# Combine phase of a four-layer residual kernel: semaphores of the expert-row gathers and layout of the receptance weight

A Trainium2 kernel in raw Bass, reviewed for correctness before it was run.

## The reference

~~~python
import numpy as np
import jax
import jax.numpy as jnp
def _softmax(x, axis=-1):
    return jax.nn.softmax(x, axis=axis)
def _gelu(x):
    return jax.nn.gelu(x, approximate=True)
def _silu(x):
    return jax.nn.silu(x)
def _sigmoid(x):
    return jax.nn.sigmoid(x)
def _layernorm(x, axis=-1, eps=1e-05):
    m = jnp.mean(x, axis=axis, keepdims=True)
    v = jnp.var(x, axis=axis, keepdims=True)
    return (x - m) / jnp.sqrt(v + eps)
def _scatter_add(tgt, idx, src, axis=0):
    return tgt.at[idx].add(src)
def _segment_sum(src, seg, n):
    return jax.ops.segment_sum(src, seg, n)
kernel_name = 'mk_cond_resid_d4_seqx_r2_cf53df'
def setup_inputs(seed: int=0):
    np.random.seed(seed)
    _w = jnp.asarray
    def _rec_inputs():
        import jax
        import jax.numpy as jnp
        _rk = jax.random.key(seed)
        x = -1.528e-05 + 0.9999 * jax.random.normal(jax.random.fold_in(_rk, 1), (2, 2048, 512), jnp.float32)
        _lenS = 2048 - jax.random.randint(jax.random.fold_in(_rk, 7), (2,), 0, max(1, 2048 // 4) + 1, jnp.int32)
        _lenS2 = 2048 - jax.random.randint(jax.random.fold_in(_rk, 8), (2,), 0, max(1, 2048 // 4) + 1, jnp.int32)
        cond_1024 = -0.00608245 + 1.00131 * jax.random.normal(jax.random.fold_in(_rk, 11), (2, 512), jnp.float32)
        itok_BxS_2_50255 = jax.random.randint(jax.random.fold_in(_rk, 12), (2, 2048), 2, 25128, jnp.int32)
        return (x, cond_1024, itok_BxS_2_50255)
    x, cond_1024, itok_BxS_2_50255 = _rec_inputs()
    def _L0_cond_setup():
        import jax, jax.numpy as jnp
        import numpy as np
        LATENT = 512
        key = jax.random.key(seed)
        k1, k2, k3, k4 = jax.random.split(key, 4)
        B, T, D = (64, 256, LATENT)
        h_t = jax.random.normal(k1, (B, D), dtype=jnp.float32)
        z = jax.random.normal(k2, (B, T, D), dtype=jnp.float32)
        bound = 1.0 / np.sqrt(2 * D)
        W = jax.random.uniform(k3, (D, 2 * D), minval=-bound, maxval=bound, dtype=jnp.float32)
        b = jax.random.uniform(k4, (D,), minval=-bound, maxval=bound, dtype=jnp.float32)
        alpha = jnp.full((D,), 0.1, dtype=jnp.float32)
        return {'h_t': h_t, 'z': z, 'W': W, 'b': b, 'alpha': alpha}
    _L0_cond_all = _L0_cond_setup()
    _L0_cond_in = {k: v for k, v in _L0_cond_all.items() if k in ('W', 'b', 'alpha')}
    del _L0_cond_all
    def _L1_cond_setup():
        import jax, jax.numpy as jnp
        import numpy as np
        HASH_PRIME = 5099
        MIN_CAPACITY = 4
        key = jax.random.key(seed)
        ks = jax.random.split(key, 8)
        B, T, D, F, E = (8, 1024, 512, 1024, 16)
        return {'x': jax.random.normal(ks[0], (B, T, D), dtype=jnp.float32), 'token_ids': jax.random.randint(ks[1], (B, T), 0, 50257, dtype=jnp.int32), 'shift_state': jax.random.normal(ks[2], (B, D), dtype=jnp.float32), 'time_maa_k': jax.random.uniform(ks[3], (D,), dtype=jnp.float32), 'time_maa_r': jax.random.uniform(ks[4], (D,), dtype=jnp.float32), 'w_recept': jax.random.normal(ks[5], (D, D), dtype=jnp.float32) * 0.02, 'w_key': jax.random.normal(ks[6], (E, D, F), dtype=jnp.float32) * 0.02, 'w_value': jax.random.normal(ks[7], (E, F, D), dtype=jnp.float32) * 0.02}
    _L1_cond_all = _L1_cond_setup()
    _L1_cond_in = {k: v for k, v in _L1_cond_all.items() if k in ('time_maa_k', 'time_maa_r', 'w_recept', 'w_key', 'w_value')}
    del _L1_cond_all
    def _L2_cond_setup():
        import jax, jax.numpy as jnp
        import numpy as np
        B, T, D_IN, V_IN, E = (64, 128, 512, 512, 512)
        key = jax.random.key(seed)
        ks = jax.random.split(key, 16)
        s = 0.01
        return {'video': jax.random.normal(ks[0], (B, V_IN), jnp.float32), 'seq': jax.random.normal(ks[1], (B, T, D_IN), jnp.float32), 'W_z': jax.random.normal(ks[2], (D_IN, E), jnp.float32) * s, 'U_z': jax.random.normal(ks[3], (E, E), jnp.float32) * s, 'C_z': jax.random.normal(ks[4], (V_IN, E), jnp.float32) * s, 'b_z': jnp.zeros((E,), jnp.float32), 'W_r': jax.random.normal(ks[5], (D_IN, E), jnp.float32) * s, 'U_r': jax.random.normal(ks[6], (E, E), jnp.float32) * s, 'C_r': jax.random.normal(ks[7], (V_IN, E), jnp.float32) * s, 'b_r': jnp.zeros((E,), jnp.float32), 'W': jax.random.normal(ks[8], (D_IN, E), jnp.float32) * s, 'U': jax.random.normal(ks[9], (E, E), jnp.float32) * s, 'C': jax.random.normal(ks[10], (V_IN, E), jnp.float32) * s, 'b': jnp.zeros((E,), jnp.float32)}
    _L2_cond_all = _L2_cond_setup()
    _L2_cond_in = {k: v for k, v in _L2_cond_all.items() if k in ('W_z', 'U_z', 'C_z', 'b_z', 'W_r', 'U_r', 'C_r', 'b_r', 'W', 'U', 'C', 'b')}
    del _L2_cond_all
    def _L3_cond_setup():
        import jax, jax.numpy as jnp
        import numpy as np
        B, T, D = (128, 32, 512)
        ADA, INTER, RANK = (512, 512, 8)
        LN_EPS = 1e-05
        def _layernorm(x, g, b):
            mu = jnp.mean(x, axis=-1, keepdims=True)
            var = jnp.var(x, axis=-1, keepdims=True)
            return (x - mu) * jax.lax.rsqrt(var + LN_EPS) * g + b
        key = jax.random.key(seed)
        ks = jax.random.split(key, 9)
        return {'x': jax.random.normal(ks[0], (B, T, D), dtype=jnp.float32), 'ada_emb': jax.random.normal(ks[1], (B, ADA), dtype=jnp.float32), 'base_layer': jax.random.normal(ks[2], (D, D), dtype=jnp.float32), 'w1': jax.random.normal(ks[3], (ADA, INTER), dtype=jnp.float32) * 0.02, 'b1': jnp.zeros((INTER,), dtype=jnp.float32), 'w2': jax.random.normal(ks[4], (INTER, 2 * D * RANK), dtype=jnp.float32) * 0.02, 'b2': jnp.zeros((2 * D * RANK,), dtype=jnp.float32), 'ln_g': jnp.ones((ADA,), dtype=jnp.float32), 'ln_b': jnp.zeros((ADA,), dtype=jnp.float32)}
    _L3_cond_all = _L3_cond_setup()
    _L3_cond_in = {k: v for k, v in _L3_cond_all.items() if k in ('base_layer', 'w1', 'b1', 'w2', 'b2', 'ln_g', 'ln_b')}
    del _L3_cond_all
    return {'x': x, 'cond_1024': cond_1024, 'itok_BxS_2_50255': itok_BxS_2_50255, 'L0_cond_W': _L0_cond_in['W'], 'L0_cond_b': _L0_cond_in['b'], 'L0_cond_alpha': _L0_cond_in['alpha'], 'L1_cond_time_maa_k': _L1_cond_in['time_maa_k'], 'L1_cond_time_maa_r': _L1_cond_in['time_maa_r'], 'L1_cond_w_recept': _L1_cond_in['w_recept'], 'L1_cond_w_key': _L1_cond_in['w_key'], 'L1_cond_w_value': _L1_cond_in['w_value'], 'L2_cond_W_z': _L2_cond_in['W_z'], 'L2_cond_U_z': _L2_cond_in['U_z'], 'L2_cond_C_z': _L2_cond_in['C_z'], 'L2_cond_b_z': _L2_cond_in['b_z'], 'L2_cond_W_r': _L2_cond_in['W_r'], 'L2_cond_U_r': _L2_cond_in['U_r'], 'L2_cond_C_r': _L2_cond_in['C_r'], 'L2_cond_b_r': _L2_cond_in['b_r'], 'L2_cond_W': _L2_cond_in['W'], 'L2_cond_U': _L2_cond_in['U'], 'L2_cond_C': _L2_cond_in['C'], 'L2_cond_b': _L2_cond_in['b'], 'L3_cond_base_layer': _L3_cond_in['base_layer'], 'L3_cond_w1': _L3_cond_in['w1'], 'L3_cond_b1': _L3_cond_in['b1'], 'L3_cond_w2': _L3_cond_in['w2'], 'L3_cond_b2': _L3_cond_in['b2'], 'L3_cond_ln_g': _L3_cond_in['ln_g'], 'L3_cond_ln_b': _L3_cond_in['ln_b']}
def reference(x, cond_1024, itok_BxS_2_50255, L0_cond_W, L0_cond_b, L0_cond_alpha, L1_cond_time_maa_k, L1_cond_time_maa_r, L1_cond_w_recept, L1_cond_w_key, L1_cond_w_value, L2_cond_W_z, L2_cond_U_z, L2_cond_C_z, L2_cond_b_z, L2_cond_W_r, L2_cond_U_r, L2_cond_C_r, L2_cond_b_r, L2_cond_W, L2_cond_U, L2_cond_C, L2_cond_b, L3_cond_base_layer, L3_cond_w1, L3_cond_b1, L3_cond_w2, L3_cond_b2, L3_cond_ln_g, L3_cond_ln_b):
    import jax
    import jax.numpy as jnp
    def _L0_cond_ref(h_t, z, W, b, alpha):
        import jax, jax.numpy as jnp
        import numpy as np
        LATENT = 512
        D = h_t.shape[-1]
        Wh = W[:, :D]
        Wz = W[:, D:]
        leak = 1.0 - alpha
        def step(h, z_t):
            gate = jax.nn.sigmoid(h @ Wh.T + z_t @ Wz.T + b)
            h_new = jnp.tanh(h * leak + gate * z_t)
            return (h_new, h_new)
        _, hs = jax.lax.scan(step, h_t, jnp.swapaxes(z, 0, 1))
        return jnp.swapaxes(hs, 0, 1)
    def _L1_cond_ref(x, token_ids, shift_state, time_maa_k, time_maa_r, w_recept, w_key, w_value):
        import jax, jax.numpy as jnp
        import numpy as np
        HASH_PRIME = 5099
        MIN_CAPACITY = 4
        B, T, D = x.shape
        E = w_key.shape[0]
        N = B * T
        C = max(MIN_CAPACITY, N // E)
        xprev = jnp.concatenate([shift_state[:, None, :], x[:, :-1]], axis=1)
        dxprev = xprev - x
        xk = x + dxprev * time_maa_k
        xr = x + dxprev * time_maa_r
        e_idx = token_ids.reshape(N).astype(jnp.int32) * HASH_PRIME % E
        onehot = (e_idx[:, None] == jnp.arange(E, dtype=jnp.int32)[None, :]).astype(jnp.int32)
        pos = jnp.take_along_axis(jnp.cumsum(onehot, axis=0), e_idx[:, None], axis=1)[:, 0] - 1
        keep = pos < C
        slot = jnp.where(keep, e_idx * C + pos, E * C)
        xk_flat = xk.reshape(N, D)
        buf = jnp.zeros((E * C + 1, D), dtype=x.dtype).at[slot].set(xk_flat)
        expert_in = buf[:E * C].reshape(E, C, D)
        h = jnp.square(jax.nn.relu(jnp.einsum('ecd,edf->ecf', expert_in, w_key)))
        expert_out = jnp.einsum('ecf,efd->ecd', h, w_value)
        out_pad = jnp.concatenate([expert_out.reshape(E * C, D), jnp.zeros((1, D), dtype=x.dtype)], axis=0)
        y = out_pad[slot].reshape(B, T, D)
        r = jax.nn.sigmoid(jnp.einsum('btd,ed->bte', xr, w_recept))
        return r * y
    def _L2_cond_ref(video, seq, W_z, U_z, C_z, b_z, W_r, U_r, C_r, b_r, W, U, C, b):
        import jax, jax.numpy as jnp
        import numpy as np
        B, T, D_IN, V_IN, E = (64, 128, 512, 512, 512)
        vz = video @ C_z + b_z
        vr = video @ C_r + b_r
        vh = video @ C + b
        xz = jnp.einsum('btd,de->bte', seq, W_z)
        xr = jnp.einsum('btd,de->bte', seq, W_r)
        xh = jnp.einsum('btd,de->bte', seq, W)
        def step(h, xs):
            xzt, xrt, xht = xs
            z = jax.nn.sigmoid(xzt + h @ U_z + vz)
            r = jax.nn.sigmoid(xrt + h @ U_r + vr)
            hh = jnp.tanh(xht + r * h @ U + vh)
            h_new = (1.0 - z) * h + z * hh
            return (h_new, h_new)
        h0 = jnp.zeros((seq.shape[0], U.shape[0]), seq.dtype)
        xs = (jnp.swapaxes(xz, 0, 1), jnp.swapaxes(xr, 0, 1), jnp.swapaxes(xh, 0, 1))
        _, out_t = jax.lax.scan(step, h0, xs)
        return jnp.swapaxes(out_t, 0, 1)
    def _L3_cond_ref(x, ada_emb, base_layer, w1, b1, w2, b2, ln_g, ln_b):
        import jax, jax.numpy as jnp
        import numpy as np
        B, T, D = (128, 32, 512)
        ADA, INTER, RANK = (512, 512, 8)
        LN_EPS = 1e-05
        def _layernorm(x, g, b):
            mu = jnp.mean(x, axis=-1, keepdims=True)
            var = jnp.var(x, axis=-1, keepdims=True)
            return (x - mu) * jax.lax.rsqrt(var + LN_EPS) * g + b
        b, t, d = x.shape
        ae = _layernorm(ada_emb, ln_g, ln_b)
        h = jax.nn.gelu(ae @ w1 + b1, approximate=False)
        xw = h @ w2 + b2
        x_a, x_b = jnp.split(xw, 2, axis=-1)
        x_a = x_a.reshape(b, d, RANK)
        x_b = x_b.reshape(b, d, RANK)
        layer = base_layer[None, :, :] + jnp.einsum('bdr,bkr->bdk', x_a, x_b)
        out = jnp.einsum('btc,bco->bto', x, layer)
        return x + out
    x = x + _L0_cond_ref(cond_1024, x, L0_cond_W, L0_cond_b, L0_cond_alpha)
    x = x + _L1_cond_ref(x, itok_BxS_2_50255, cond_1024, L1_cond_time_maa_k, L1_cond_time_maa_r, L1_cond_w_recept, L1_cond_w_key, L1_cond_w_value)
    x = x + _L2_cond_ref(cond_1024, x, L2_cond_W_z, L2_cond_U_z, L2_cond_C_z, L2_cond_b_z, L2_cond_W_r, L2_cond_U_r, L2_cond_C_r, L2_cond_b_r, L2_cond_W, L2_cond_U, L2_cond_C, L2_cond_b)
    x = x + _L3_cond_ref(x, cond_1024, L3_cond_base_layer, L3_cond_w1, L3_cond_b1, L3_cond_w2, L3_cond_b2, L3_cond_ln_g, L3_cond_ln_b)
    return x
_drawn_inputs = setup_inputs
def setup_inputs(seed=0):
    import zlib
    import numpy as np
    out = dict(_drawn_inputs(seed))
    spreads = {'L0_cond_alpha': (0.10000000149011612, 0.6),
     'L2_cond_b_z': (0.0, 0.8),
     'L2_cond_b_r': (0.0, 2.0),
     'L2_cond_b': (0.0, 0.1),
     'L3_cond_b1': (0.0, 0.502),
     'L3_cond_b2': (0.0, 0.1),
     'L3_cond_ln_g': (1.0, 0.6),
     'L3_cond_ln_b': (0.0, 0.8)}
    factors = {'L0_cond_b': 28.577,
     'L1_cond_time_maa_r': 6.711,
     'L1_cond_w_recept': 2.754,
     'L2_cond_W_z': 3.1,
     'L2_cond_U_z': 8.0,
     'L2_cond_C_z': 5.102,
     'L2_cond_W_r': 8.0,
     'L2_cond_U_r': 57.878,
     'L2_cond_C_r': 8.0,
     'L2_cond_U': 3.094}
    for name, (base, spread) in spreads.items():
        noise = np.random.default_rng([zlib.crc32(name.encode()), seed]).standard_normal(out[name].shape)
        drawn = base * np.exp(spread * noise) if base else spread * noise
        out[name] = jnp.asarray(drawn.astype(out[name].dtype))
    for name, factor in factors.items():
        out[name] = (out[name] * factor).astype(out[name].dtype)
    return out
~~~

## The kernel before

This version failed with a semaphore race:

~~~text
SemaphoreRace: PE (I-3276) waits for semaphore $158 g_gathered >= 16, which can be met by Pool (I-3360) (incremented it to 16) and also by Pool (I-3369) (incremented it to 64): on hardware the wait may pass after either.
~~~

Parts that the change does not touch are left out, as marked.

~~~python
import concourse.bass as bass
from concourse import mybir
from contextlib import ExitStack
F32 = mybir.dt.float32
BF16 = mybir.dt.bfloat16
I32 = mybir.dt.int32
ALU = mybir.AluOpType
ACT = mybir.ActivationFunctionType
AX_X = mybir.AxisListType.X
P = 128
B = 2
T = 2048
D = 512
NG = 4
KC = D // P
S = KC * B
TC = 256
NCH = T // TC
TOKC = TC * B
U = 32
HB = U // 2
NBLK = TC // U
E = 16
F = 1024
FC = F // P
CAP = B * T // E
SC = CAP // P
NTOK = B * T
NT = NTOK // P
TPC = TOKC // P
TH = TC // P
RANK = 8
LN_EPS = 1e-5
NPIECE = 2 * D * RANK // D
HASH = 5099 % E
# ... lines 36 to 39 left out
def turned(t):
    return t[:, 0:P].rearrange("p (c r) -> p c r", c=KC)[:, :, 0:B]
def wait_alone(k, engine, sem, value):
    engine.wait_ge(sem, value)
    engine.sem_inc(k.passed, 1)
def matvec(pe, bank, w, h):
# ... lines 46 to 51 left out
def chunk_steps(a, c, shift=1):
    return a[:, bass.ds(c * (TC * S) + shift * S, TC * S)].rearrange("p (t c b) -> p t c b", c=KC, b=B)
def conditioning(nc, k, dram):
    with ExitStack() as ctx:
        sb = lambda n, s, d=F32: ctx.enter_context(nc.sbuf_tensor(n, s, d))
        sem = lambda n: ctx.enter_context(nc.semaphore(n))
# ... lines 58 to 71 left out
        hid = sb("hidden", [P, S])
        loads, loads2, low_loaded = sem("c_loads"), sem("c_base"), sem("c_low")
        w2_in = [sem("c_w2_even"), sem("c_w2_odd")]
        xw_ps, xw_ready = sem("c_xw_ps"), sem("c_xw_ready")
        xw_out = [sem("c_xw_out_even"), sem("c_xw_out_odd")]
        v, pes, acts, lowps, lowuse = sem("c_dve"), sem("c_pe"), sem("c_act"), sem("c_lowps"), sem("c_lowuse")
        bank = k.banks
        block = ctx.enter_context(nc.Block())
        @block.sync
        def _(sp):
            sp.dma_start(k.A[:, 0:S], dram["cond"]).then_inc(loads, 16)
            sp.dma_start(lnb[:], dram["lnb"]).then_inc(loads, 16)
            sp.dma_start(k.bgru[:], dram["bgru"]).then_inc(loads, 16)
            sp.dma_start(w1[:], dram["w1"]).then_inc(loads, 16)
            for g in range(3):
                sp.dma_start(cw[:, g], dram["cg"][g]).then_inc(loads, 16)
            with sp.Fori(0, NPIECE // 2) as i:
                for s in range(2):
                    sp.wait_ge(xw_ready, 2 * i + s + 1)
                    sp.dma_start(w2[:, s], dram["w2"][:, bass.ds(2 * i + s, 1)].rearrange("p o k n -> p (o k) n")).then_inc(w2_in[s], 16)
                    sp.dma_start(b2[:, s], dram["b2"][:, bass.ds((2 * i + s) * D, D)]).then_inc(w2_in[s], 16)
            sp.dma_start(base[:], dram["base"]).then_inc(loads2, 16)
            for c in range(NCH):
# ... lines 95 to 102 left out
        def _(dve):
# ... lines 104 to 109 left out
            step(dve.memset(ones[:], 1.0))
            dve.wait_ge(loads, 16 * 7)
            dve.wait_ge(pes, 1)
            step(dve.tensor_copy(st[:, 0:2], bank[0][:, 0:2]))
# ... lines 114 to 146 left out
        def _(act):
# ... lines 148 to 153 left out
            with act.Fori(0, NPIECE // 2) as i:
                for s in range(2):
                    act.wait_ge(xw_ready, 2 * i + s + 3)
                    act.dma_start(dram["xw"][:, bass.ds(2 * i + s, 1), :].rearrange("b o n -> b (o n)"), xw[:, s]).then_inc(xw_out[s], 16)
        @block.tensor
        def _(pe):
# ... lines 160 to 164 left out
            pe.wait_ge(v, 1)
            pe.wait_ge(loads, 16 * 7)
            cond = grouped(k.A[:, 0:S])
            over_features(bank[0][:, 0:2], lambda c: ones[:], lambda c: cond[:, c, :]).then_inc(pes, 1)
# ... lines 169 to 191 left out
def routing(nc, k, dram):
    with ExitStack() as ctx:
        sb = lambda n, s, d=F32: ctx.enter_context(nc.sbuf_tensor(n, s, d))
        sem = lambda n: ctx.enter_context(nc.semaphore(n))
# ... lines 196 to 211 left out
        zeros = sb("r_zeros", [P, D])
        tok_in, made, v, counted, zero_out = sem("r_tok"), sem("r_made"), sem("r_dve"), sem("r_counted"), sem("r_zero_out")
        block = ctx.enter_context(nc.Block())
        @block.sync
# ... lines 216 to 234 left out
        def _(dve):
# ... lines 236 to 272 left out
            step(dve.tensor_scalar(slot[:], slot[:], float(E * CAP), None, ALU.add))
            step(dve.tensor_copy(k.get[:], slot[:]))
        @block.tensor
        def _(pe):
# ... lines 277 to 281 left out
def leaky_recurrence(nc, k, dram):
    with ExitStack() as ctx:
        sb = lambda n, s, d=F32: ctx.enter_context(nc.sbuf_tensor(n, s, d))
        sem = lambda n: ctx.enter_context(nc.semaphore(n))
# ... lines 286 to 295 left out
        pre, gate, gx, hl, u_ = (sb(n, [P, S]) for n in ("pre", "gate", "gate_x", "h_leak", "update"))
        loads, ready = sem("l0_loads"), sem("l0_ready")
        proj, projected = sem("l0_proj"), sem("l0_projected")
        staged, hw_ready, pre_ready, gate_ready, chain, h_ready, added = (sem("l0_" + n) for n in (
            "staged", "hw_ready", "pre_ready", "gate_ready", "chain", "h_ready", "added"))
        hw = k.banks[4]
        block = ctx.enter_context(nc.Block())
        @block.sync
        def _(sp):
            sp.dma_start(wh[:], dram["wh"]).then_inc(loads, 16)
            sp.dma_start(wz[:], dram["wz"]).then_inc(loads, 16)
            sp.dma_start(vecs[:], dram["l0v"]).then_inc(loads, 16)
        @block.tensor
        def _(pe):
            pe.wait_ge(loads, 48)
            pe.wait_ge(k.x_loaded, 16 * NCH)
            pe.wait_ge(ready, 1)
# ... lines 313 to 325 left out
        def _(act):
            act.wait_ge(ready, 1)
            with act.Fori(0, NCH) as c:
# ... lines 329 to 333 left out
                with act.Fori(0, NBLK) as i:
                    for u in range(U):
# ... lines 336 to 339 left out
                        if u % HB == 0:
                            act.wait_ge(added, (c * NBLK + i) * 2 + u // HB + 1)
                        act.activation(steps8(h_ring, u), u_[:], ACT.Tanh).then_inc(h_ready, 1)
        @block.gpsimd
        def _(pool):
            pool.sem_inc(added, 2)
            with pool.Fori(0, NCH) as c:
                wait_alone(k, pool, projected, (c + 1) * KC)
                for half in range(2):
                    a, b = half * HB * S, (half + 1) * HB * S
                    pool.tensor_copy(xz_ring[:, a:b], xz[:, a:b]).then_inc(staged, 1)
                    pool.tensor_copy(x_ring[:, a:b], k.A[:, bass.ds(S + c * (TC * S) + a, HB * S)]).then_inc(staged, 1)
                with pool.Fori(0, NBLK - 1) as i:
                    for half in range(2):
                        a, b = half * HB * S, (half + 1) * HB * S
                        at = i * (U * S) + a
                        pool.wait_ge(h_ready, c * TC + i * U + (half + 1) * HB + 1)
                        here = k.A[:, bass.ds(S + c * (TC * S) + at, HB * S)]
                        pool.tensor_tensor(here, here, h_ring[:, a:b], ALU.add).then_inc(added, 1)
                        pool.tensor_copy(xz_ring[:, a:b], xz[:, bass.ds(at + U * S, HB * S)]).then_inc(staged, 1)
                        pool.tensor_copy(x_ring[:, a:b], k.A[:, bass.ds(S + U * S + c * (TC * S) + at, HB * S)]).then_inc(staged, 1)
                for half in range(2):
                    a, b = half * HB * S, (half + 1) * HB * S
                    pool.wait_ge(h_ready, c * TC + (NBLK - 1) * U + (half + 1) * HB + 1)
                    here = k.A[:, bass.ds(S + c * (TC * S) + (NBLK - 1) * U * S + a, HB * S)]
                    pool.tensor_tensor(here, here, h_ring[:, a:b], ALU.add).then_inc(added, 1)
        @block.vector
        def _(dve):
            dve.wait_ge(loads, 48)
            for b in range(B):
                dve.tensor_scalar(grouped(leak[:])[:, :, b], vecs[:, 1, :], -1.0, 1.0, ALU.mult, ALU.add)
# ... lines 371 to 392 left out
def experts(nc, k, dram):
    with ExitStack() as ctx:
        sb = lambda n, s, d=F32: ctx.enter_context(nc.sbuf_tensor(n, s, d))
        sem = lambda n: ctx.enter_context(nc.semaphore(n))
        maa = sb("maa", [P, 2, KC])
        key = [sb(f"w_key{s}", [P, KC, FC, P]) for s in range(2)]
        val = [sb(f"w_value{s}", [P, FC, D]) for s in range(2)]
        w_in = [sem(f"m_w_in{s}") for s in range(2)]
        maa_in, shifted, mixed, rows_t, rows_ready, idx_ready, scattered, rows_free = (sem("m_" + n) for n in (
            "maa_in", "shifted", "mixed", "rows_t", "rows_ready", "idx_ready", "scattered", "rows_free"))
        with ExitStack() as c1:
            dx = c1.enter_context(nc.sbuf_tensor("dx", [P, TC, KC, B], F32))
            xk = c1.enter_context(nc.sbuf_tensor("xk", [P, KC, B, TC], F32))
            rows = c1.enter_context(nc.sbuf_tensor("rows", [P, TPC, D], F32))
            put = [c1.enter_context(nc.sbuf_tensor(f"put{n}", [P, 1], I32)) for n in range(TPC)]
# ... lines 408 to 415 left out
            def _(dve):
                dve.wait_ge(maa_in, 16)
                dve.sem_inc(mixed, 1)
                with dve.Fori(0, NCH) as c:
                    dve.tensor_tensor(dx[:], chunk_steps(k.A, c, 0), chunk_steps(k.A, c), ALU.subtract).then_inc(shifted, 1)
                    dve.wait_ge(shifted, c + 1)
                    dve.wait_ge(rows_t, c * TPC + TPC)
                    for o in range(KC):
                        last = dve.scalar_tensor_tensor(xk[:, o].rearrange("p b t -> p t b"), dx[:, :, o, :], maa[:, 0, o:o + 1],
                                                 chunk_steps(k.A, c)[:, :, o, :], ALU.mult, ALU.add)
                    last.then_inc(mixed, 1)
                    dve.wait_ge(mixed, c + 2)
                    wait_alone(k, dve, rows_free, c + 1)
                    for n in range(TPC):
                        last = dve.tensor_copy(put[n][:], k.put[:, bass.ds(c * TH + (n // TH) * (NT // B) + n % TH, 1)])
                    last.then_inc(idx_ready, 1)
            @block.tensor
            def _(pe):
                pe.sem_inc(rows_t, TPC)
                with pe.Fori(0, NCH) as c:
                    pe.wait_ge(mixed, c + 2)
                    for n in range(TPC):
                        pe.wait_ge(rows_ready, c * TPC + n + 1)
# ... lines 439 to 450 left out
            def _(pool):
                pool.sem_inc(rows_free, 1)
                with pool.Fori(0, NCH) as c:
                    pool.wait_ge(idx_ready, c + 1)
                    for n in range(TPC):
                        wait_alone(k, pool, rows_ready, c * TPC + n + 1 + TPC)
                        pool.indirect_dma_start(out=dram["expert_in"][:, :], out_offset=bass.IndirectOffsetOnAxis(ap=put[n][:, 0:1], axis=0),
                                                in_=rows[:, n, :], in_offset=None).then_inc(scattered, 16)
                    pool.wait_ge(scattered, 16 * TPC * (c + 1))
                    pool.sem_inc(rows_free, 1)
        with ExitStack() as c2:
            xin = [c2.enter_context(nc.sbuf_tensor(f"xin{s}", [P, SC, D], F32)) for s in range(2)]
            xt = c2.enter_context(nc.sbuf_tensor("xt", [P, KC, CAP], F32))
            rel = [c2.enter_context(nc.sbuf_tensor(f"relu{s}", [P, CAP], F32)) for s in range(2)]
            hid = c2.enter_context(nc.sbuf_tensor("hid", [P, FC, CAP], F32))
            yo = c2.enter_context(nc.sbuf_tensor("yo", [P, SC, D], F32))
            x_in = [c2.enter_context(nc.semaphore(f"m_x_in{s}")) for s in range(2)]
            turned_ps, xt_ready, key_ps, rel_ready, hid_ready, val_ps, yo_ready, y_out = (
                c2.enter_context(nc.semaphore("m_" + n)) for n in (
# ... lines 470 to 472 left out
            def _(sp):
                for s in range(2):
                    sp.dma_start(xin[s][:], dram["expert_in"][s * CAP:(s + 1) * CAP, :].rearrange("(s p) d -> p s d", p=P)).then_inc(x_in[s], 16)
                with sp.Fori(0, E // 2 - 1) as i:
                    for s in range(2):
                        sp.wait_ge(val_ps, (2 * i + s + 2) * SC)
                        nxt = 2 * i + s + 2
                        sp.dma_start(key[s][:], dram["w_key"][bass.ds(nxt, 1)].rearrange("e p a b c -> (e p) a b c")).then_inc(w_in[s], 16)
                        sp.dma_start(val[s][:], dram["w_value"][bass.ds(nxt, 1)].rearrange("e p a b -> (e p) a b")).then_inc(w_in[s], 16)
                        sp.dma_start(xin[s][:], dram["expert_in"][bass.ds(nxt * CAP, CAP), :].rearrange("(s p) d -> p s d", p=P)).then_inc(x_in[s], 16)
            @block.tensor
            def _(pe):
                pe.sem_inc(key_ps, FC)
                pe.sem_inc(val_ps, SC)
                with pe.Fori(0, E // 2) as i:
                    for s in range(2):
                        e = 2 * i + s
                        pe.wait_ge(x_in[s], 16 * i + 16)
                        pe.wait_ge(xt_ready, e * SC + SC)
                        for h in range(SC):
                            for o in range(KC):
                                last = pe.transpose(k.banks[h][:, o * P:(o + 1) * P], xin[s][:, h, o * P:(o + 1) * P], k.ident[:])
                            last.then_inc(turned_ps, 1)
                        pe.wait_ge(w_in[s], 32 * i + 32)
                        pe.wait_ge(xt_ready, e * SC + 2 * SC)
                        for f in range(FC):
                            pe.wait_ge(rel_ready, e * FC + f + 1)
                            for o in range(KC):
                                last = pe.matmul(k.banks[2 + f % 2][:, 0:CAP], key[s][:, o, f, :], xt[:, o, :], start=(o == 0), stop=(o == KC - 1))
                            last.then_inc(key_ps, 1)
                        pe.wait_ge(hid_ready, e * FC + FC + 2)
                        pe.wait_ge(yo_ready, e * SC + SC)
                        for h in range(SC):
                            for f in range(FC):
                                last = pe.matmul(k.banks[4 + h][:, :], hid[:, f, h * P:(h + 1) * P], val[s][:, f, :], start=(f == 0), stop=(f == FC - 1))
                            last.then_inc(val_ps, 1)
            @block.scalar
            def _(act):
                act.sem_inc(rel_ready, 2)
                with act.Fori(0, E) as e:
                    for f in range(FC):
                        act.wait_ge(key_ps, e * FC + f + 1 + FC)
                        act.wait_ge(hid_ready, e * FC + f + 1)
                        act.activation(rel[f % 2][:], k.banks[2 + f % 2][:, 0:CAP], ACT.Relu).then_inc(rel_ready, 1)
                    act.wait_ge(yo_ready, e * SC + 2 * SC)
                    act.dma_start(dram["expert_out"][bass.ds(e * CAP, CAP), :].rearrange("(s p) d -> p s d", p=P), yo[:]).then_inc(y_out, 16)
                act.wait_ge(y_out, 16 * (E + 1))
            @block.vector
            def _(dve):
                dve.sem_inc(xt_ready, SC)
                dve.sem_inc(hid_ready, 2)
                dve.sem_inc(yo_ready, SC)
                dve.sem_inc(y_out, 16)
                with dve.Fori(0, E) as e:
                    dve.wait_ge(key_ps, e * FC + FC)
                    for h in range(SC):
                        dve.wait_ge(turned_ps, e * SC + h + 1)
                        dve.tensor_copy(xt[:, :, h * P:(h + 1) * P], k.banks[h][:, :].rearrange("p (c t) -> p c t", c=KC)).then_inc(xt_ready, 1)
                    dve.wait_ge(val_ps, e * SC + SC)
                    for f in range(FC):
                        dve.wait_ge(rel_ready, e * FC + f + 1 + 2)
                        dve.tensor_tensor(hid[:, f, :], rel[f % 2][:], rel[f % 2][:], ALU.mult).then_inc(hid_ready, 1)
                    dve.wait_ge(y_out, 16 * e + 16)
                    for h in range(SC):
                        dve.wait_ge(val_ps, e * SC + h + 1 + SC)
                        dve.tensor_copy(yo[:, h, :], k.banks[4 + h][:, :]).then_inc(yo_ready, 1)
def combine(nc, k, dram):
    with ExitStack() as ctx:
        sb = lambda n, s, d=F32: ctx.enter_context(nc.sbuf_tensor(n, s, d))
        sem = lambda n: ctx.enter_context(nc.semaphore(n))
        maa = sb("maa_again", [P, 2, KC])
        wr = sb("w_recept", [P, KC, KC, P])
        dx = sb("dxr", [P, TC, KC, B])
        xr = sb("xr", [P, KC, TOKC])
        r = sb("recept", [P, KC, TC, B])
        get = [sb(f"get{n}", [P, 1], I32) for n in range(TPC)]
        y = sb("y_rows", [P, TPC, D])
        ry = sb("r_times_y", [P, TPC, KC, P])
        loads, shifted, mixed, r_ps, r_ready, idx_ready, gathered, yt_ps, mulled, added = (sem("g_" + n) for n in (
            "loads", "shifted", "mixed", "r_ps", "r_ready", "idx_ready", "gathered", "yt_ps", "mulled", "added"))
        block = ctx.enter_context(nc.Block())
        @block.sync
        def _(sp):
            sp.dma_start(maa[:], dram["maa"]).then_inc(loads, 16)
            sp.dma_start(wr[:], dram["w_recept"]).then_inc(loads, 16)
        @block.vector
        def _(dve):
            dve.wait_ge(loads, 32)
            dve.sem_inc(mulled, TPC)
            with dve.Fori(0, NCH) as i:
                c = (NCH - 1) - i
                wait_alone(k, dve, yt_ps, i * TPC + TPC)
                for n in range(TPC):
                    last = dve.tensor_copy(get[n][:], k.get[:, bass.ds(c * TH + (n // TH) * (NT // B) + n % TH, 1)])
                last.then_inc(idx_ready, 1)
                dve.tensor_tensor(dx[:], chunk_steps(k.A, c, 0), chunk_steps(k.A, c), ALU.subtract).then_inc(shifted, 1)
                dve.wait_ge(shifted, i + 1)
                dve.wait_ge(r_ps, i * KC + KC)
                for o in range(KC):
                    last = dve.scalar_tensor_tensor(xr[:, o].rearrange("p (t b) -> p t b", b=B), dx[:, :, o, :], maa[:, 1, o:o + 1],
                                                    chunk_steps(k.A, c)[:, :, o, :], ALU.mult, ALU.add)
                last.then_inc(mixed, 1)
                dve.wait_ge(r_ready, i * KC + 2 * KC)
                for n in range(TPC):
                    b, h = n // TH, n % TH
                    dve.wait_ge(yt_ps, i * TPC + n + 1 + TPC)
                    dve.tensor_tensor(ry[:, n], r[:, :, h * P:(h + 1) * P, b], k.banks[4 + n][:, :].rearrange("p (c t) -> p c t", c=KC), ALU.mult).then_inc(mulled, 1)
                    dve.wait_ge(mulled, i * TPC + n + 1 + TPC)
                    here = k.A[:, bass.ds(S + c * (TC * S) + h * (P * S), P * S)].rearrange("p (t c b) -> p c t b", c=KC, b=B)[:, :, :, b]
                    dve.tensor_tensor(here, here, ry[:, n], ALU.add).then_inc(added, 1)
                dve.wait_ge(added, (i + 1) * TPC)
        @block.tensor
        def _(pe):
            pe.wait_ge(loads, 32)
            pe.sem_inc(yt_ps, TPC)
            pe.sem_inc(r_ps, KC)
            with pe.Fori(0, NCH) as i:
                pe.wait_ge(mixed, i + 1)
                pe.wait_ge(r_ready, i * KC + KC)
                for o in range(KC):
                    for q in range(KC):
                        last = pe.matmul(k.banks[o][:, :], wr[:, q, o, :], xr[:, q, :], start=(q == 0), stop=(q == KC - 1))
                    last.then_inc(r_ps, 1)
                for n in range(TPC):
                    pe.wait_ge(gathered, 16 * (i * TPC + n + 1))
                    pe.wait_ge(mulled, i * TPC + n + 1)
                    for o in range(KC):
                        last = pe.transpose(k.banks[4 + n][:, o * P:(o + 1) * P], y[:, n, o * P:(o + 1) * P], k.ident[:])
                    last.then_inc(yt_ps, 1)
        @block.scalar
        def _(act):
            act.sem_inc(r_ready, KC)
            with act.Fori(0, NCH) as i:
                act.wait_ge(mulled, i * TPC + TPC)
                for o in range(KC):
                    act.wait_ge(r_ps, i * KC + o + 1 + KC)
                    act.activation(r[:, o].rearrange("p t b -> p (t b)"), k.banks[o][:, :], ACT.Sigmoid).then_inc(r_ready, 1)
        @block.gpsimd
        def _(pool):
            with pool.Fori(0, NCH) as i:
                pool.wait_ge(idx_ready, i + 1)
                wait_alone(k, pool, yt_ps, i * TPC + TPC)
                for n in range(TPC):
                    pool.indirect_dma_start(out=y[:, n, :], out_offset=None, in_=dram["expert_out"][:, :],
                                            in_offset=bass.IndirectOffsetOnAxis(ap=get[n][:, 0:1], axis=0)).then_inc(gathered, 16)
def gru(nc, k, dram):
    Z, R, H = range(3)
    with ExitStack() as ctx:
        sb = lambda n, s, d=F32: ctx.enter_context(nc.sbuf_tensor(n, s, d))
        sem = lambda n: ctx.enter_context(nc.semaphore(n))
        ug = sb("gru_u", [P, 3, KC, D])
        wg = sb("gru_w", [P, 3, KC, KC, P])
        xg = sb("gru_x", [P, 3, TC * S])
        x_ring = sb("g_ring", [P, 3, U * S])
        h_ring = sb("gh_ring", [P, U * S])
        tz, tr, th = (sb(n, [P, P]) for n in ("hz_t", "hr_t", "hh_t"))
        pz, pr, ph, gz, gr, gh, rh, zh, keep = (sb(n, [P, S]) for n in (
            "pre_z", "pre_r", "pre_h", "gate_z", "gate_r", "cand", "rh", "z_cand", "keep_h"))
        loads, ready = sem("r_loads"), sem("r_ready")
        proj, projected, staged, added = (sem("r_" + n) for n in ("proj", "projected", "staged", "added"))
        r_ps, z_ps, h_ps, pre_r, pre_z, pre_h, r_gate, z_gate, cand, rh_ready, chain, h_ready = (sem("r_" + n) for n in (
            "r_ps", "z_ps", "h_ps", "pre_r", "pre_z", "pre_h", "r_gate", "z_gate", "cand", "rh_ready", "chain", "h_ready"))
        bz, br, bh = k.banks[4], k.banks[5], k.banks[6]
        block = ctx.enter_context(nc.Block())
        @block.sync
        def _(sp):
            for g in range(3):
                sp.dma_start(ug[:, g], dram["ug"][g]).then_inc(loads, 16)
                sp.dma_start(wg[:, g], dram["wg"][g]).then_inc(loads, 16)
        @block.tensor
        def _(pe):
            pe.wait_ge(loads, 96)
            pe.wait_ge(ready, 1)
            pe.sem_inc(proj, 4)
            with pe.Fori(0, NCH) as c:
                for g in range(3):
                    for o in range(KC):
                        pe.wait_ge(projected, c * (3 * KC) + g * KC + o + 1)
                        for q in range(KC):
                            last = pe.matmul(k.banks[o][:, :], wg[:, g, q, o, :], chunk_steps(k.A, c)[:, :, q, :],
                                             start=(q == 0), stop=(q == KC - 1))
                        last.then_inc(proj, 1)
                with pe.Fori(0, NBLK) as i:
                    for u in range(U):
                        st = c * TC + i * U + u
                        h = grouped(steps8(h_ring, (u - 1) % U))
                        pe.wait_ge(h_ready, st + 1)
                        matvec(pe, br, ug[:, R], h).then_inc(r_ps, 1)
                        matvec(pe, bz, ug[:, Z], h).then_inc(z_ps, 1)
                        pe.wait_ge(rh_ready, st + 1)
                        matvec(pe, bh, ug[:, H], grouped(rh[:])).then_inc(h_ps, 1)
        @block.scalar
        def _(act):
            act.wait_ge(ready, 1)
            act.sem_inc(projected, 4)
            with act.Fori(0, NCH) as c:
                act.wait_ge(added, 16 * c + 2)
                for g in range(3):
                    for o in range(KC):
                        act.wait_ge(proj, c * (3 * KC) + g * KC + o + 1 + 4)
                        for b in range(B):
                            last = act.activation(xg[:, g].rearrange("p (t c b) -> p t c b", c=KC, b=B)[:, :, o, b],
                                                  k.banks[o][:, :].rearrange("p (t b) -> p t b", b=B)[:, :, b],
                                                  ACT.Identity, bias=k.vg[:, g, o * B + b:o * B + b + 1])
                        last.then_inc(projected, 1)
                with act.Fori(0, NBLK) as i:
                    for u in range(U):
                        st = c * TC + i * U + u
                        act.wait_ge(pre_r, st + 1)
                        act.activation(gr[:], pr[:], ACT.Sigmoid).then_inc(r_gate, 1)
                        act.wait_ge(pre_z, st + 1)
                        act.activation(gz[:], pz[:], ACT.Sigmoid).then_inc(z_gate, 1)
                        act.wait_ge(pre_h, st + 1)
                        act.activation(gh[:], ph[:], ACT.Tanh).then_inc(cand, 1)
        @block.gpsimd
        def _(pool):
            pool.sem_inc(added, 2)
            with pool.Fori(0, NCH) as c:
                wait_alone(k, pool, projected, (c + 1) * (3 * KC) + 4)
# ... lines 692 to 694 left out
                with pool.Fori(0, NBLK - 1) as i:
                    for half in range(2):
                        a, b = half * HB * S, (half + 1) * HB * S
                        at = i * (U * S) + a
                        pool.wait_ge(h_ready, c * TC + i * U + (half + 1) * HB + 1)
                        here = k.A[:, bass.ds(S + c * (TC * S) + at, HB * S)]
                        pool.tensor_tensor(here, here, h_ring[:, a:b], ALU.add).then_inc(added, 1)
                        pool.tensor_copy(x_ring[:, :, a:b], xg[:, :, bass.ds(at + U * S, HB * S)]).then_inc(staged, 1)
                for half in range(2):
                    a, b = half * HB * S, (half + 1) * HB * S
                    pool.wait_ge(h_ready, c * TC + (NBLK - 1) * U + (half + 1) * HB + 1)
                    here = k.A[:, bass.ds(S + c * (TC * S) + (NBLK - 1) * U * S + a, HB * S)]
                    pool.tensor_tensor(here, here, h_ring[:, a:b], ALU.add).then_inc(added, 1)
        @block.vector
        def _(dve):
# ... lines 710 to 720 left out
            with dve.Fori(0, NCH) as c:
                with dve.Fori(0, NBLK) as i:
                    for u in range(U):
                        st = c * TC + i * U + u
                        h = steps8(h_ring, (u - 1) % U)
                        if u % HB == 0:
                            dve.wait_ge(staged, (c * NBLK + i) * 2 + (u // HB) + 1)
                            dve.wait_ge(added, (c * NBLK + i) * 2 + (u // HB) + 1)
                        pre_activation(br, tr, R, u, pr, r_ps, st, 1, pre_r)
                        dve.wait_ge(r_gate, st + 1)
                        dve.tensor_tensor(rh[:], gr[:], h, ALU.mult).then_inc(rh_ready, 1)
# ... lines 732 to 739 left out
def adapted_output(nc, k, dram, out):
    with ExitStack() as ctx:
        sem = lambda n: ctx.enter_context(nc.semaphore(n))
        o_sb = [ctx.enter_context(nc.sbuf_tensor(f"out_sb{s}", [P, TC * S], F32)) for s in range(2)]
        out_ps, out_ready = sem("o_ps"), sem("o_ready")
        stored = [sem("o_stored0"), sem("o_stored1")]
        block = ctx.enter_context(nc.Block())
        @block.tensor
# ... lines 748 to 770 left out
                                                 k.banks[o][:, :].rearrange("p (b t) -> p b t", b=B), ALU.mult, ALU.add).then_inc(out_ready, 1)
        @block.sync
        def _(sp):
            with sp.Fori(0, NCH // 2) as i:
                for s in range(2):
                    c = 2 * i + s
                    sp.wait_ge(out_ready, c * KC + 2 * KC)
                    sp.dma_start(out[:, bass.ds(c * (TC * S), TC * S)], o_sb[s][:]).then_inc(stored[s], 16)
            for s in range(2):
                sp.wait_ge(stored[s], 16 * (NCH // 2) + 16)
class Kept:
    pass
def cond_resid_program(nc, dram, out):
    dram["xw"] = nc.dram_tensor("adapter_rows", (B, NPIECE, D), F32, kind="Internal").ap()
    dram["expert_in"] = nc.dram_tensor("expert_in", (E * CAP + NTOK, D), F32, kind="Internal").ap()
    dram["expert_out"] = nc.dram_tensor("expert_out", (E * CAP + 1, D), F32, kind="Internal").ap()
    with ExitStack() as ctx:
        k = Kept()
        keep = lambda n, s, d=F32: ctx.enter_context(nc.sbuf_tensor(n, s, d))
        k.A = keep("acts", [P, (T + 1) * S])
        k.layer = keep("layer", [P, B, KC, D])
        k.vg = keep("gru_const", [P, 3, S])
        k.bgru = keep("gru_bias", [P, 3, KC])
        k.ident = keep("ident", [P, P])
        k.put = keep("put", [P, NT], I32)
        k.get = keep("get", [P, NT], I32)
        k.banks = [ctx.enter_context(nc.psum_tensor(f"bank{n}", [P, 512], F32)) for n in range(8)]
        k.passed = ctx.enter_context(nc.semaphore("passed"))
        k.x_loaded = ctx.enter_context(nc.semaphore("x_loaded"))
        conditioning(nc, k, dram)
        routing(nc, k, dram)
        leaky_recurrence(nc, k, dram)
        experts(nc, k, dram)
        combine(nc, k, dram)
        gru(nc, k, dram)
        adapted_output(nc, k, dram, out)
def kernel(**inputs):
    import numpy as np
    import concourse.bacc as bacc
    from concourse.bass_utils import run_bass_kernel_spmd
    def features_first(a, *axes):
        a = np.ascontiguousarray(a)
        for ax in sorted((x % a.ndim for x in axes), reverse=True):
            s = a.shape
            a = a.reshape(s[:ax] + (4, 4, 32) + s[ax + 1:])
            a = np.moveaxis(a, ax + 1, ax)
            a = a.reshape(s[:ax] + (4, 128) + s[ax + 1:])
        return a
    def moving(w):
        return np.ascontiguousarray(features_first(w, 0).transpose(1, 0, 2))
    def stationary(w):
        return np.ascontiguousarray(features_first(w, 0, 1).transpose(1, 0, 2, 3))
    def vector(v):
        return features_first(v, 0).T
    a = {n: np.asarray(v) for n, v in inputs.items()}
    w0 = a["L0_cond_W"]
    x = features_first(a["x"], 2).transpose(3, 1, 2, 0)
    wk = features_first(a["L1_cond_w_key"], 1).reshape(E, KC, P, FC, P).transpose(0, 2, 1, 3, 4)
    wv = features_first(a["L1_cond_w_value"], 2).reshape(E, FC, P, KC * P).transpose(0, 2, 1, 3)
    w2 = features_first(a["L3_cond_w2"], 0).reshape(KC, P, 2, KC, KC, 32, RANK)
    w2 = w2.transpose(1, 2, 6, 0, 4, 3, 5).reshape(P, NPIECE, KC, D)
    b2 = a["L3_cond_b2"].reshape(2, 4, 4, 32, RANK).transpose(0, 4, 2, 1, 3).reshape(1, NPIECE * D)
    arrays = {
        "x": x.reshape(P, T * S),
        "cond": features_first(a["cond_1024"], 1).transpose(2, 1, 0).reshape(P, S),
        "tok": a["itok_BxS_2_50255"].reshape(NT, P).T,
        "wh": moving(w0[:, :D].T),
        "wz": stationary(w0[:, D:].T),
        "l0v": np.stack([vector(a["L0_cond_b"]), vector(a["L0_cond_alpha"])], 1),
        "maa": np.stack([vector(a["L1_cond_time_maa_k"]), vector(a["L1_cond_time_maa_r"])], 1),
        "w_recept": stationary(a["L1_cond_w_recept"]),
        "w_key": wk,
        "w_value": wv,
        "ug": np.stack([moving(a["L2_cond_" + n]) for n in ("U_z", "U_r", "U")]),
        "wg": np.stack([stationary(a["L2_cond_" + n]) for n in ("W_z", "W_r", "W")]),
        "cg": np.stack([stationary(a["L2_cond_" + n]) for n in ("C_z", "C_r", "C")]),
        "bgru": np.stack([vector(a["L2_cond_" + n]) for n in ("b_z", "b_r", "b")], 1),
        "base": stationary(a["L3_cond_base_layer"]).reshape(P, KC, D),
        "w1": stationary(a["L3_cond_w1"]),
        "w2": w2,
        "b2": np.broadcast_to(b2, (B, NPIECE * D)),
        "lnb": np.stack([vector(a["L3_cond_" + n]) for n in ("ln_g", "ln_b", "b1")], 1),
    }
    arrays = {f"in_{n}": np.ascontiguousarray(v) for n, v in arrays.items()}
    nc = bacc.Bacc("TRN2", target_bir_lowering=False, num_devices=1)
    dram = {n[3:]: nc.dram_tensor(n, v.shape, mybir.dt.from_np(v.dtype), kind="ExternalInput").ap() for n, v in arrays.items()}
    out = nc.dram_tensor("out", (P, T * S), F32, kind="ExternalOutput").ap()
    cond_resid_program(nc, dram, out)
    got = run_bass_kernel_spmd(nc, [arrays], core_ids=[0]).results[0]["out"]
    return np.ascontiguousarray(np.asarray(got).reshape(4, 32, T, KC, B).transpose(4, 2, 0, 3, 1).reshape(B, T, D))
~~~

## The change

The combine phase gathers each token's expert output row, turns the rows feature-first on TensorE, multiplies them by a sigmoid receptance gate and adds the product into the resident activations. The change gives each of the four gathers of a trip its own completion semaphore, so that every transpose waits for exactly the rows it reads. It also lays the receptance weight out with its input features on the contraction axis, as `einsum('btd,ed->bte')` asks.

~~~diff
--- before.py
+++ after.py
@@ -547,10 +547,11 @@
         r = sb("recept", [P, KC, TC, B])
         get = [sb(f"get{n}", [P, 1], I32) for n in range(TPC)]
         y = sb("y_rows", [P, TPC, D])
         ry = sb("r_times_y", [P, TPC, KC, P])
-        loads, shifted, mixed, r_ps, r_ready, idx_ready, gathered, yt_ps, mulled, added = (sem("g_" + n) for n in (
-            "loads", "shifted", "mixed", "r_ps", "r_ready", "idx_ready", "gathered", "yt_ps", "mulled", "added"))
+        loads, shifted, mixed, r_ps, r_ready, idx_ready, yt_ps, mulled, added = (sem("g_" + n) for n in (
+            "loads", "shifted", "mixed", "r_ps", "r_ready", "idx_ready", "yt_ps", "mulled", "added"))
+        gathered = [sem(f"g_gathered{n}") for n in range(TPC)]
         block = ctx.enter_context(nc.Block())
         @block.sync
         def _(sp):
             sp.dma_start(maa[:], dram["maa"]).then_inc(loads, 16)
@@ -593,9 +594,9 @@
                     for q in range(KC):
                         last = pe.matmul(k.banks[o][:, :], wr[:, q, o, :], xr[:, q, :], start=(q == 0), stop=(q == KC - 1))
                     last.then_inc(r_ps, 1)
                 for n in range(TPC):
-                    pe.wait_ge(gathered, 16 * (i * TPC + n + 1))
+                    pe.wait_ge(gathered[n], 16 * i + 16)
                     pe.wait_ge(mulled, i * TPC + n + 1)
                     for o in range(KC):
                         last = pe.transpose(k.banks[4 + n][:, o * P:(o + 1) * P], y[:, n, o * P:(o + 1) * P], k.ident[:])
                     last.then_inc(yt_ps, 1)
@@ -613,9 +614,9 @@
                 pool.wait_ge(idx_ready, i + 1)
                 wait_alone(k, pool, yt_ps, i * TPC + TPC)
                 for n in range(TPC):
                     pool.indirect_dma_start(out=y[:, n, :], out_offset=None, in_=dram["expert_out"][:, :],
-                                            in_offset=bass.IndirectOffsetOnAxis(ap=get[n][:, 0:1], axis=0)).then_inc(gathered, 16)
+                                            in_offset=bass.IndirectOffsetOnAxis(ap=get[n][:, 0:1], axis=0)).then_inc(gathered[n], 16)
 def gru(nc, k, dram):
     Z, R, H = range(3)
     with ExitStack() as ctx:
         sb = lambda n, s, d=F32: ctx.enter_context(nc.sbuf_tensor(n, s, d))
@@ -837,9 +838,9 @@
         "wh": moving(w0[:, :D].T),
         "wz": stationary(w0[:, D:].T),
         "l0v": np.stack([vector(a["L0_cond_b"]), vector(a["L0_cond_alpha"])], 1),
         "maa": np.stack([vector(a["L1_cond_time_maa_k"]), vector(a["L1_cond_time_maa_r"])], 1),
-        "w_recept": stationary(a["L1_cond_w_recept"]),
+        "w_recept": stationary(a["L1_cond_w_recept"].T),
         "w_key": wk,
         "w_value": wv,
         "ug": np.stack([moving(a["L2_cond_" + n]) for n in ("U_z", "U_r", "U")]),
         "wg": np.stack([stationary(a["L2_cond_" + n]) for n in ("W_z", "W_r", "W")]),
~~~

## The check

The check is the build for the chip, then a run in the instruction-level simulator with its race detector on. The run must end, and the outputs must be finite and agree with the reference within bounds. The ways it can end:

A. it passes
B. a data race: two accesses to the same memory (SBUF, PSUM or DRAM) that nothing orders, a PSUM bank conflict among them
C. a semaphore race: a wait that different increments can meet, or an increment or clear that is not ordered with a wait and can change what the wait sees
D. deadlock or hang: instructions wait on each other for ever, whether the build finds the cycle, the simulator stops, or the run times out
E. NaN or inf turns up in an output or on the way
F. wrong values: finite, but they differ from the reference by more than the check allows
G. a read of memory that was never written or still holds another tile's data, or an access out of bounds
H. the build refuses the kernel: no space, an operand or instruction that the hardware rules do not allow, or a check of the builder such as low-precision accumulation
I. the chip stops the program with an error

## The review, before the run

**The gather semaphores.** TPC = 512/128 = 4 and NCH = 8.
- The old wait, `gathered >= 16`, could be filled by any of four gathers in flight. The Trainium skill's DMA page says to keep one semaphore per in-flight slot.
- Now gather n of trip i raises `gathered[n]` from 16i to 16i+16, and PE waits `16 * i + 16`.
- A second gather must not be in flight on the same semaphore. Pool issues trip i+1 only after `wait_alone(k, pool, yt_ps, i * TPC + TPC)`, which is then `yt_ps >= 4(i+1)+4`.
- `yt_ps` starts at 4 and gains one per n. That value therefore means the n=3 transposes of trip i are done, and all four gather waits came before them. Each wait has one possible filler.

**Buffers of the combine phase.**
- `y[:, n, :]`: rewritten only after the same `yt_ps` wait. Safe.
- `get[n]`: DVE waits `yt_ps >= i*TPC+TPC` before the copies, and Pool waits `idx_ready >= i+1`. Safe.
- Banks 4..7: PE waits `mulled >= i*TPC+n+1`. With the initial 4, that is the multiply of slot n in trip i-1. Safe.
- Banks 0..3: PE waits `r_ready >= i*KC+KC`, and ACT waits `r_ps >= i*KC+o+1+KC`. Safe.
- `r`: ACT waits `mulled >= i*TPC+TPC` before overwriting. `xr`: DVE waits `r_ps >= i*KC+KC`. `ry`: DVE waits `added` at the end of the trip. Safe.
- `k.A`: the trips run from the last chunk down, so the shifted read of chunk c sees values without the residual. Position 0 holds `cond`, which is the shift state.
- Three extra semaphores: `g_gathered` was $158, far below 256.
- No wait cycle: trip 0 is released by `sem_inc` of `mulled`, `yt_ps`, `r_ps` and `r_ready`.

**Receptance weight.**
- `stationary` puts axis 0 on partitions as the contraction axis, read as `wr[:, q, o, :]`. The reference contracts the second axis of `w_recept[e, d]`, so `.T` is right.
- `wz` and `wh` are already transposed. `W_*`, `C_*`, `U_*`, `w1` and `base_layer` contract axis 0 and need no transpose.
- `features_first` copies to contiguous memory first, so the view is harmless.
- The `w2` and `b2` permutations give pieces (half, rank) with columns (c, p). The final transpose of `out` inverts the same feature map.

**Phases after the earlier stop.** The earlier message names the combine phase, so the phases after it may not have been exercised.
- GRU projection: item j = 12c+4g+o waits `projected >= j+1` with initial 4, so bank o was emptied four items ago. Safe.
- `xg`: ACT waits `added >= 16c+2`. Pool adds 7·2+2 = 16 times per chunk, with initial 2. Pool's copies out of `xg` precede the last add.
- `h_ring`: DVE waits `added >= (c*NBLK+i)*2+half+1`. With initial 2, that is the add of the same half one block earlier. Safe.
- `x_ring`: Pool refills a half only after `h_ready` covers its 16 steps.
- GRU order of operations: `rh` is formed before the `U` product, as `r * h @ U` parses.
- Banks 4 to 6 were fully written in combine, so the transposes there read finite values.
- Output: the final wait of 80 per slot equals four stores of 16 plus an initial 16. The initial increment lies in lines not shown.

**Numerics.** The visible tensors of both recurrences are fp32. The gates and `tanh` bound the state over 2048 steps.

**Least trusted place.** The DVE half of `gru` and the body of `adapted_output` deserve the least trust. Their chain waits and PSUM groups are not shown, and a value fault in `conditioning` would show only in the final comparison.

Chances: A 0.62, B 0.07, C 0.06, D 0.05, E 0.02, F 0.14, G 0.02, H 0.01, I 0.01.

Forecast: A

## The result

The version passed the check.

## Why

The pass rests on two repairs in the combine phase and on waits that were already there.

**One filler per gather wait.** In the version before, all four gathers of a trip raised one `gathered` by 16. The tool reported that the wait for 16 could be met by an increment to 16 and also by one to 64. 64 is 4 · 16, the sum of one trip's four gathers, so PE could not tell whose rows had landed.

Now gather n raises `gathered[n]`, and PE waits `pe.wait_ge(gathered[n], 16 * i + 16)`. The failing run and the passing run decide this part.

**Never two gathers in flight on one semaphore.** Pool issues trip i only after `wait_alone(k, pool, yt_ps, i * TPC + TPC)`.
- `yt_ps` starts at 4 through `pe.sem_inc(yt_ps, TPC)` and stands at 4(i+1) once trip i-1 has turned its four row blocks.
- Inside the loop PE raises `yt_ps` only after its wait on `gathered[n]`, so every earlier gather has landed by then.
- The same wait protects `y[:, n, :]` from being overwritten early. DVE's own wait for that value protects `get[n]`.

**Slips near this edit (not run).** Suppose the target had stayed `16 * (i * TPC + n + 1)` with four semaphores. Take PE in trip 0 at n = 1, before its transposes, and Pool at the top of trip 1, before its gathers. PE would wait for `gathered[1] >= 32`, which needs Pool's second gather on that slot. Pool would stop at `idx_ready >= 2`, which DVE raises only after `yt_ps >= 8`, and that needs PE's remaining transposes: a deadlock. Pool's `yt_ps` wait is not the only guard of `y`: Pool also waits `idx_ready >= i + 1`, which DVE raises in trip i only after its own wait for the same `yt_ps` value.

**Receptance weight.** The matmul uses `wr[:, q, o, :]` as stationary operand and `xr[:, q, :]` as moving operand, so axis 0 of the array given to `stationary` is contracted. The reference's `'btd,ed->bte'` contracts the second axis of `w_recept`, and the host now passes `stationary(a["L1_cond_w_recept"].T)`.

The matrix is 512 by 512, so the untransposed form fits every shape and would give finite gates from the wrong weights. The earlier report names only the race, so no value comparison of the untransposed form is shown. No run of a version with only the semaphore repair is shown.

**Updating `k.A` in place.** `c = (NCH - 1) - i` walks the chunks downwards. Chunk c reads the last step of chunk c-1 as its previous token before that chunk is changed. `dve.wait_ge(added, (i + 1) * TPC)` finishes each trip's adds before the next trip reads. An upward walk would mix the residual into the shifted input (not run).

**What stays open.** The pass does not show how near the output lies to the allowed difference. It also does not show how far off the untransposed weight alone would have been. The omitted lines are covered by the passing run, not by this account.

## On a chip

A simulator pass does not settle the accuracy of the chip's Sigmoid and Tanh, which feed two recurrences of 2048 steps. The Trainium skill's ScalarE page says these functions are evaluated from piecewise cubic tables generated to error budgets of 40 ULP for sigmoid and 4 for tanh. No chip run is shown, so the final difference there is unknown.

## The review in hindsight

The forecast was right, and two steps decided it. The first was to go beyond the new wait value and ask whether a second gather could be in flight on the same semaphore. The review closed that with `wait_alone(k, pool, yt_ps, i * TPC + TPC)` and the starting value 4.

The second was to treat the host-side `.T` as a change in its own right. The review checked it against `einsum('btd,ed->bte')` and then asked whether `wz`, `W_*`, `C_*`, `U_*`, `w1` and `base_layer` needed the same treatment.

It also noted that the earlier stop lay in the combine phase and counted through the later phases that were printed. The 0.14 left on wrong values was fair, since no earlier run shown had reported on the outputs.

One line is thinner than it reads: "`g_gathered` was $158, far below 256" takes a semaphore's number as a measure of how many are in use. Nothing printed shows how numbers are assigned. The passing build settles the point.

## What to carry to other kernels

When several DMAs in flight raise one semaphore, a wait for less than their full sum does not say which one landed; give each slot its own semaphore. Then recompute the wait target for the new count per trip, and find the wait that keeps the next trip's DMA on that slot from starting early. After a run that stopped on a race, review the values too: a square weight passed in the wrong orientation fits every shape, so check its contraction axis against the reference.
